# A change to a kernel

A Trainium2 kernel in raw Bass. Each change is traced through the code before it is run; then its result is given, and at the end why.

## The inputs

From the reference program:

~~~python
kernel_name = 'mk_adaln_ffn_d1_seqx_r8_489a11'
~~~

The reference program's inputs, by name, type and shape:

~~~text
x: float32 [8, 128, 256]
cond_2048: float32 [8, 256]
L0_cond_ada_w: float32 [256, 1536]
L0_cond_ada_b: float32 [1536]
L0_cond_qkv_w: float32 [256, 6144]
L0_cond_qkv_b: float32 [6144]
L0_cond_out_w: float32 [2048, 256]
L0_cond_out_b: float32 [256]
L0_cond_ffn_w1: float32 [256, 1024]
L0_cond_ffn_b1: float32 [1024]
L0_cond_ffn_w2: float32 [1024, 256]
L0_cond_ffn_b2: float32 [256]
L0_ffn_W_fc: float32 [1024, 256]
L0_ffn_W_proj: float32 [256, 1024]
~~~

## The kernel

This version passes the check below. Parts that the changes do not touch are left out, as marked.

~~~python
from contextlib import ExitStack
import concourse.bass as bass
from concourse import mybir
F32 = mybir.dt.float32
F32R = mybir.dt.float32r
BF16 = mybir.dt.bfloat16
ALU = mybir.AluOpType
ACT = mybir.ActivationFunctionType
AX = mybir.AxisListType
P = 128
B = 8
D = 256
KD = D // P
H = 16
HG = 4
NG = H // HG
SQ = 4
NQ = B // SQ
# ... lines 19 to 21 left out
UG = NQ * HG
NU = NG * UG
# ... lines 24 to 36 left out
BQ, BK, BV, BS, BO, BY = 0, 1, 2, 3, 4, 6
def adaln_block(nc, x, cond, ada_w, ada_b, qkv_w, qkv_b, out_w, out_b, ffn_w1, ffn_b1, ffn_w2, ffn_b2,
                w_fc, w_proj, out):
    ctx = ExitStack()
    with ctx:
        def sb(name, shape, dt=F32):
            return ctx.enter_context(nc.sbuf_tensor(name, shape, dt))
        def sem(name):
            return ctx.enter_context(nc.semaphore(name))
        xt = sb("xt", [P, B, D])
        xr = sb("xr", [P, B, D])
        yT = sb("yT", [P, KD, B * P])
        xfull = sb("xfull", [P, KD, TQ])
        x_hi = sb("x_hi", [P, KD, B * P], F32R)
        x_lo = sb("x_lo", [P, KD, B * P], F32R)
# ... lines 52 to 72 left out
        vals = nc.alloc_sbuf_tensor_at("vals", [P, B, HG * P], F32, offset=hid_at)
# ... lines 74 to 101 left out
        t_w = sb("t_w", [P, NG, 2 * PIECE], BF16)
        condT = sb("condT", [P, KD, B])
        bias = sb("bias", [P, NBIAS])
        ada = sb("ada", [P, NA, B])
        ident = sb("ident", [P, P])
        ident_bf = sb("ident_bf", [P, P], BF16)
        neg_half = sb("neg_half", [P, SQ])
        stats = sb("stats", [P, 2 * B, 6])
        mv = sb("mv", [P, 2 * B, 2])
        var_eps = sb("var_eps", [P, 2 * B])
        rstd = sb("rstd", [P, 2 * B])
        scratch = sb("scratch", [P, SQ])
        ones = sb("ones", [P, 2])
        root = sb("root", [P, B])
        rms_eps = sb("rms_eps", [P, 1])
        rms = sb("rms", [P, B])
        xn = prob[:, :, :, :].rearrange("p a s t -> p (a s t)").rearrange("p (s d) -> p s d", s=SQ)
        rows = t_up[:, :].bitcast(F32)
        crow, arow, brow = rows[0:B, 0:D], rows[0:NA, D:D + P], rows[0:NBIAS - NA, D + P:D + 2 * P]
        ada_w1 = hbuf[:, :, :]
        ada_w2 = t_w[:, :, :].rearrange("p g n -> p (g n)").bitcast(F32).rearrange("p (k n) -> p k n", k=KD)
        xT = xr[:, :, :].rearrange("p (k a) d -> p k (a d)", k=KD)
        raw_w1 = raw_qk[:, :, :].rearrange("p a b -> p (a b)")
        xn2 = raw_qk[:, 2:4, :].rearrange("p a b -> p (a b)").rearrange("p (s d) -> p s d", s=SQ)
# ... lines 126 to 137 left out
        w2T = wqk_lo[:, :, :].rearrange("p a b -> p (a b)")
        bank = [ctx.enter_context(nc.psum_tensor(f"bank{n}", [P, TQ], F32)) for n in range(8)]
        cond_in, arow_in, bias_in, ada1_in, ada2_in = (
            sem(n) for n in ("cond_in", "arow_in", "bias_in", "ada1_in", "ada2_in"))
        x0_in, x1_in = [sem("x0a_in"), sem("x0b_in")], sem("x1_in")
        st0_done, mv0_done, ve0_done, rstd0_done = (sem(n) for n in ("st0_done", "mv0_done", "ve0_done", "rstd0_done"))
        scale_bias = sem("scale_bias")
        wqk0_in = sem("wqk0_in")
        wqk_in, wv_in, wo_in, tern_in = sem("wqk_in"), sem("wv_in"), sem("wo_in"), sem("tern_in")
        w1_in, w2_in, out_done_dma = sem("w1_in"), sem("w2_in"), sem("out_stored")
        zeroed, ident_set, half_set = sem("zeroed"), sem("ident_set"), sem("half_set")
        small_t, small_cp = sem("small_t"), sem("small_cp")
        ada_mm, ada_ready = sem("ada_mm"), sem("ada_ready")
        st_done, mv_done, ve_done, rstd_done, xn_done, xt_done = (
# ... lines 152 to 158 stand in the diff
        w1_h, w1_l, w2_h, w2_l = (sem(n) for n in ("w1_h", "w1_l", "w2_h", "w2_l"))
        q_mm, k_mm, s_mm, t_mm, v_mm, pv_mm, out_mm = (
            sem(n) for n in ("q_mm", "k_mm", "s_mm", "t_mm", "v_mm", "pv_mm", "out_mm"))
        exp_done, p_done, v_done, o_h, o_l = (sem(n) for n in ("exp_done", "p_done", "v_done", "o_h", "o_l"))
        q0_done, k0_done, q1_done, k1_done = (sem(n) for n in ("q0_done", "k0_done", "q1_done", "k1_done"))
        p1_mm, p2_mm, p3_mm, p4_mm, p5_mm, p6_mm, p7_mm = (sem(f"p{n}_mm") for n in range(1, 8))
        p1_cp, u2_cp, u3_cp = sem("p1_cp"), sem("u2_cp"), sem("u3_cp")
        xc_raw, xc_h, xc_l = sem("xc_raw"), sem("xc_h"), sem("xc_l")
        ws_raw, ws_h, ws_l = sem("ws_raw"), sem("ws_h"), sem("ws_l")
        max_done, rinv_done, y_acc = (sem(n) for n in ("max_done", "rinv_done", "y_acc"))
        norm_done = sem("norm_done")
        t_cast, t_summed, t_scaled, t_thrd, t_cmp, t_q, t_done = (
            sem(n) for n in ("t_cast", "t_summed", "t_scaled", "t_thrd", "t_cmp", "t_q", "t_done"))
        gate_mul, gated, gt_mm, xraw_mm, xT_done = (
            sem(n) for n in ("gate_mul", "gated", "gt_mm", "xraw_mm", "xT_done"))
        f1_mm, gelu_done, h_h, h_l, f2_mm, f2_gated, x3_done = (
            sem(n) for n in ("f1_mm", "gelu_done", "h_h", "h_l", "f2_mm", "f2_gated", "x3_done"))
        wt_mm, w1T_done, w2T_done = sem("wt_mm"), sem("w1T_done"), sem("w2T_done")
        relu_done, scaled, last_done = sem("relu_done"), sem("scaled"), sem("last_done")
        z_mm, r_done, r_h, r_l, sq_done, sq_sum, sum_mm, y3_mm, fin = (
            sem(n) for n in ("z_mm", "r_done", "r_h", "r_l", "sq_done", "sq_sum", "sum_mm", "y3_mm", "fin"))
        ones_set, root_done, rms_done, eps_set = sem("ones_set"), sem("root_done"), sem("rms_done"), sem("eps_set")
        block = ctx.enter_context(nc.Block())
        qkv_v = qkv_w.rearrange("(k p) (s g n) -> g s p k n", p=P, s=3, g=NG)
        out_v = out_w.rearrange("(g a p) d -> g p a d", g=NG, a=HG)
        w2_v = ffn_w2.rearrange("(n c p) d -> n p c d", n=2, p=P)
        fc_v = w_fc.rearrange("(g n p) d -> g p n d", g=NG, p=P)
        proj_v = w_proj.rearrange("(m p) (g c) -> g p m c", p=P, g=NG)
        BE = BO + 1
        PAIR_AT = {4: 0, 0: 1, 1: 2, 2: 3}
        V_AT = {3: ((4, BQ), (5, BK), (6, BQ), (7, BE)), 5: ((0, BQ), (1, BK)), 6: ((2, BQ),), 7: ((3, BK),)}
        V_LAST = {3: ((4, BQ), (5, BK)), 4: ((6, BE),), 5: ((7, BE),)}
# ... lines 191 to 193 left out
        ON_SCALAR = (3, 5)
        BACK = ((BE, BK), (BE, BO))
        Y3 = (2, 3, 4, 5, 7, 2, 3, 6)
        V_FIRST = (BV, BO, BO + 1, BY)
        def v_count(G, b):
            return UG * G + (b + 1 if b >= SQ else UG + b + 1)
        def group_units(G, js):
            for j in js:
                yield (G, j) if j < UG else (G + 1, j - UG)
        def pair_head(G, j):
            return (G + 1, 0) if j == 4 else (G, PAIR_AT[j])
        def head(G, a):
            return HG * G + a
        def pair(G, a):
# ... lines 208 to 213 stand in the diff
            if quad == 1:
                return hid_hi[:, c, :], hid_lo[:, c, :]
            if c < 4:
                return tuple(t[:, c, :] for t in w1_chunks)
            return tuple(t[:, c % 2, :] for t in (wv_chunks if c < 6 else wo_chunks))
        @block.sync
        def _(sp):
            for h in range(2):
                s = slice(h * SQ // 2, (h + 1) * SQ // 2)
                sp.dma_start(xt[:, s, :], x[s].rearrange("b t d -> t b d")).then_inc(x0_in[h], 16)
            sp.dma_start(ada_w1, ada_w[:, 0:2 * D].rearrange("(k p) n -> p k n", p=P)).then_inc(ada1_in, 16)
            sp.wait_ge(x0_in[1], 16)
            for s in range(2):
                sp.dma_start(raw_qk[:, s * KD:(s + 1) * KD, 0:P], qkv_v[0, s][:, :, 0:P]).then_inc(wqk0_in, 16)
            sp.dma_start(raw_v[:, :, :], qkv_v[0, 2]).then_inc(wv_in, 16)
            for s in range(2):
                sp.dma_start(raw_qk[:, s * KD:(s + 1) * KD, P:HG * P], qkv_v[0, s][:, :, P:HG * P]).then_inc(wqk_in, 16)
            sp.dma_start(xt[:, SQ:B, :], x[SQ:B].rearrange("b t d -> t b d")).then_inc(x1_in, 16)
            sp.dma_start(ada_w2, ada_w[:, 2 * D:6 * D].rearrange("(k p) n -> p k n", p=P)).then_inc(ada2_in, 16)
            sp.dma_start(raw_o[:, :, :], out_v[0]).then_inc(wo_in, 16)
            sp.dma_start(raw_w2[:, :].rearrange("p (c d) -> p c d", c=NC // 2), w2_v[0]).then_inc(w2_in, 16)
            sp.dma_start(t_raw[:, 0, :].rearrange("p (n d) -> p n d", n=2), fc_v[0]).then_inc(tern_in, 16)
            sp.dma_start(t_raw[:, 1, :].rearrange("p (m c) -> p m c", m=2), proj_v[0]).then_inc(tern_in, 16)
            with sp.Fori(0, NG - 1) as G:
                sp.wait_ge(wv_l, KD * G + KD)
                sp.nop(nofuse=True)
                sp.dma_start(raw_v[:, :, :], qkv_v[bass.ds(G + 1, 1), 2].rearrange("a p k n -> p (a k) n")).then_inc(wv_in, 16)
                sp.wait_ge(wqk_l, HG * G + HG)
                sp.nop(nofuse=True)
                for s in range(2):
                    sp.dma_start(raw_qk[:, s * KD:(s + 1) * KD, :],
                                 qkv_v[bass.ds(G + 1, 1), s].rearrange("a p k n -> p (a k) n")).then_inc(wqk_in, 16)
                sp.wait_ge(wo_l, 2 * G + 2)
                sp.nop(nofuse=True)
# ... lines 248 to 254 stand in the diff
                             fc_v[bass.ds(G + 1, 1)].rearrange("g p n d -> p (g n) d")).then_inc(tern_in, 16)
# ... lines 256 to 262 stand in the diff
            sp.dma_start(raw_w2[:, :].rearrange("p (c d) -> p c d", c=NC // 2), w2_v[1]).then_inc(w2_in, 16)
            for b in (0, 1, 2, 3, 4, 5, 7):
                if b < B - 1:
                    sp.wait_ge(fin, b + 1)
                else:
                    sp.wait_ge(last_done, 1)
                sp.dma_start(out[b], xr[:, b, :]).then_inc(out_done_dma, 16)
            sp.wait_ge(out_done_dma, 16 * B)
        @block.gpsimd
        def _(pool):
            nc.gpsimd.memset(ident[:, :], 0.0).then_inc(zeroed, 1)
            nc.gpsimd.memset(neg_half[:, :], -0.5).then_inc(half_set, 1)
            pool.wait_ge(zeroed, 1)
            nc.gpsimd.affine_select(out=ident[:, :], in_=ident[:, :], compare_op=ALU.not_equal, fill=1.0,
                                    base=0, pattern=[[-1, P]], channel_multiplier=1).then_inc(ident_set, 1)
# ... lines 278 to 316 left out
            def ternary_values(G):
                pool.wait_ge(t_q, G + 1)
                dst = t_w[:, G, :] if isinstance(G, int) else t_w[:, bass.ds(G, 1), :].rearrange("p g n -> p (g n)")
# ... lines 320 to 333 left out
            def unit(G, j, last=False):
                if j == 4 and not last:
# ... lines 336 to 342 left out
                if j == 2:
                    if last:
# ... lines 345 to 347 left out
                if last:
# ... lines 349 to 358 left out
                    if j == 7:
                        pool.wait_ge(xn_done, 3)
# ... lines 361 to 381 left out
            pool.wait_ge(xn_done, 2)
# ... lines 383 to 388 left out
            with pool.Fori(0, NG - 1) as G:
# ... lines 390 to 395 left out
            for j in range(2, UG):
                unit(NG - 1, j, last=True)
            rstd_of(3)
            nc.gpsimd.memset(rms_eps[:, :], RMS_EPS).then_inc(eps_set, 1)
            pool.wait_ge(scaled, 1)
            nc.gpsimd.tensor_tensor(xr[:, B - 1, :], h2[:, 1, 0:D], xt[:, B - 1, :], ALU.add).then_inc(last_done, 1)
        @block.scalar
        def _(act):
            def hi_part(hi, raw, hi_sem):
                nc.scalar.activation(hi, raw, ACT.Copy).then_inc(hi_sem, 1)
            def wkeep_v(k, loaded):
                act.wait_ge(wv_in, loaded)
                hi_part(wv_hi[:, k, :], raw_v[:, k, :], wv_h)
            def wqk_hi_part(a, loaded, loads=wqk_in):
                act.wait_ge(loads, loaded)
                hi_part(wqk_hi[:, :, a * P:(a + 1) * P], raw_qk[:, :, a * P:(a + 1) * P], wqk_h)
            def wo_hi_part(n, loaded):
                act.wait_ge(wo_in, loaded)
# ... lines 414 to 425 stand in the diff
                hi_part(x_hi[:, 0, cols(quad)], xf[:, 0, :], xs_hi)
                act.wait_ge(mod_d, e + 1)
                hi_part(x_hi[:, 1, cols(quad)], xfull[:, 1, :], xs_hi)
# ... lines 429 to 435 stand in the diff
                    m.then_inc(full, 1)
                    act.wait_ge(full, 1)
                    hi_part(x_hi[:, k, SQ // 2 * P:SQ * P], xq0[:, k, SQ // 2 * P:SQ * P], hi)
            def biased_hi(hi, psum, at, ready, count, hi_sem):
                act.wait_ge(ready, count)
                act.nop(nofuse=True)
                nc.scalar.activation(hi, psum, ACT.Identity, bias=bias[:, bass.ds(at, 1)]).then_inc(hi_sem, 1)
            def keep_v(b, count, src=BV):
                act.wait_ge(v_mm, count)
                act.nop(nofuse=True)
                nc.scalar.activation(vals[:, b, :], bank[src][:, :], ACT.Copy).then_inc(v_done, 1)
            def scaled_k(dst, psum, a, ready, count, done):
                act.wait_ge(ready, count)
                act.nop(nofuse=True)
                nc.scalar.activation(dst, psum, ACT.Identity, bias=kbias[:, bass.ds(a, 1)], scale=SCALE).then_inc(done, 1)
            def keep_k0(a, count):
                scaled_k(kT[:, :], bank[BK][:, :], (HG * (NG - 1) if a == HG - 1 else 0) + a, k_mm, count, k0_done)
            def keep_q1(a, G, count):
                act.wait_ge(q_mm, count)
                nc.scalar.activation(q1T[:, a, :], bank[BQ][:, :], ACT.Identity,
                                     bias=bias[:, HG * G + QB + a:HG * G + QB + a + 1]).then_inc(q1_done, 1)
            def keep_k1(a, G, count):
                scaled_k(k1T[:, a, :], bank[BV][:, :], HG * G + a, k_mm, count, k1_done)
            def copy_p1(G, a):
                act.wait_ge(p1_mm, pair(G, a))
                act.nop(nofuse=True)
                nc.scalar.activation(p1, bank[BQ][:, :], ACT.Copy).then_inc(p1_cp, 1)
            def copy_u2(G, a):
                act.wait_ge(p6_mm, pair(G, a))
                act.nop(nofuse=True)
                nc.scalar.activation(u2, bank[BQ][:, :], ACT.Copy).then_inc(u2_cp, 1)
            def copy_u3(G, a):
                scaled_k(u3[:, :], bank[BQ][:, :], HG * G + a, p7_mm, pair(G, a), u3_cp)
            def pair_k0(G, a):
                scaled_k(kT[:, :], bank[BQ][:, :], HG * G + a, p4_mm, pair(G, a), k0_done)
# ... lines 471 to 475 left out
            def exps(i, j, seqs):
                for s in seqs:
                    e = nc.scalar.activation(prob[:, j % 2, s, :], bank[BS][:, s * P:(s + 1) * P], ACT.Exp,
                                             bias=negmax[:, j % 2, s:s + 1],
                                             accum_out=rowsum[:, j % 2, s:s + 1])
                if SQ - 1 in seqs:
                    e.then_inc(exp_done, 1)
            def o_hi_part(G, j):
                biased_hi(head_output(j)[0][:, :], bank[BO][:, :], HG * G + VB + j % HG, pv_mm, UG * G + j + 1, o_h)
            def before(G, j):
                return (G, j - 1) if j else (G - 1, UG - 1)
# ... lines 487 to 491 left out
                hi_part(w2_hi[:, n * TQ:(n + 1) * TQ], raw_w2[:, n % 2 * TQ:(n % 2 + 1) * TQ], w2_h)
            def cast_ternary(loaded):
                act.wait_ge(tern_in, loaded)
                nc.scalar.activation(t_bf[:, :], t_raw[:, :, :].rearrange("p a b -> p (a b)"), ACT.Copy).then_inc(t_cast, 1)
            def keep_p(i):
                act.wait_ge(t_mm, i + 1)
                nc.scalar.activation(probT[:, :, :].rearrange("p s t -> p (s t)"), bank[BV][:, :], ACT.Copy).then_inc(p_done, 1)
            def unit(G, j, last=False):
                i = UG * G + j
                pair_unit = j in PAIR_AT and not last
                if last and j >= UG - 2:
                    keep_p(i - 1)
                if j == 4 and not last:
                    for k in range(KD):
# ... lines 506 to 513 stand in the diff
                    keep_v(7, v_count(G, 7), BE)
                exps(i, j, range(2, SQ))
                if last and j == 2:
                    keep_k0(HG - 1, 7)
                    w2_hi_part(0)
                    w2_hi_part(1)
                if pair_unit:
                    copy_u3(*pair_head(G, j))
# ... lines 522 to 530 stand in the diff
                if not last:
                    if j in (5, 6, 7):
                        wqk_hi_part(WS_AT[j], 32 * G + 64)
                    if j in WS_AT:
                        ws_hi_part(G + 1, WS_AT[j])
                for b, src in vs[2:]:
                    keep_v(b, v_count(G, b), src)
                if pair_unit:
                    pair_k0(*pair_head(G, j))
                if j == 1:
                    wo_hi_part(0, 16 * G + 16)
                    cast_ternary(32 * G + 32)
                if j == 2:
                    wo_hi_part(1, 16 * G + 16)
                    if not last:
                        wqk_hi_part(0, 32 * G + 64)
                if last:
# ... lines 548 to 551 left out
            for src, at, n in ((qkv_b, QB, 3 * H), (out_b, OB, KD), (ffn_b1, F1B, NC), (ffn_b2, F2B, KD)):
                act.dma_start(brow[at - NA:at - NA + n, :], src.rearrange("(n p) -> n p", p=P)).then_inc(bias_in, 16)
            act.wait_ge(small_t, 1)
            nc.scalar.activation(condT[:, :, :], bank[7][:, 0:KD * B].rearrange("p (k b) -> p k b", k=KD), ACT.Copy).then_inc(small_cp, 1)
# ... lines 556 to 568 left out
            nc.scalar.activation(xT[:, 0, cols(0)], bank[BE][:, :], ACT.Copy).then_inc(xT_done, 1)
# ... lines 570 to 589 left out
            with act.Fori(0, NG - 1) as G:
                for g, j in group_units(G, range(2, UG + 2)):
                    unit(g, j)
            for j in range(2, UG):
                unit(NG - 1, j, last=True)
            modulate(2, SHIFT2, SCALE2, bank[0:2])
            keep_p(NU - 1)
            act.wait_ge(half_set, 1)
            nc.scalar.activation(scratch[:, :], neg_half[:, :], ACT.Gelu)
            def ffn1_gelu(quad, c):
# ... lines 600 to 605 left out
                if n == 0:
                    o_hi_part(NG - 1, UG - 1)
# ... lines 608 to 679 left out
            act.wait_ge(y3_mm, B)
            act.wait_ge(rms_done, 2)
            nc.scalar.activation(h2[:, 1, 0:D], bank[Y3[B - 1]][:, 0:D], ACT.Copy, scale=rms[:, B - 1:B]).then_inc(scaled, 1)
            act.wait_ge(fin, B - 1)
            act.dma_start(out[B - 2], xr[:, B - 2, :]).then_inc(out_done_dma, 16)
        @block.vector
        def _(dve):
            nc.vector.memset(yT[:, :, :], 0.0).then_inc(y_acc, 1)
            dve.wait_ge(ident_set, 1)
            nc.vector.tensor_copy(ident_bf[:, :], ident[:, :]).then_inc(ident_set, 1)
            def rows_of(e, s):
                if e < NQ:
                    return xt[:, e * SQ + s, :]
                return bank[BACK[e - NQ][s // 2]][:, s % 2 * D:(s % 2 + 1) * D]
# ... lines 694 to 698 left out
                for s in range(SQ):
                    m = nc.vector.bn_aggr(mv[:, e * SQ + s, :], stats[:, e * SQ + s, :])
                m.then_inc(mv_done, 1)
            def normalise(e):
                dve.wait_ge(mv_done, e)
                dve.wait_ge(rstd_done, e)
                if e == 1:
                    dve.wait_ge(xt0_done, 2 * KD)
                if e > 1:
                    dve.wait_ge(xt_done, e - 1)
                if e == NQ:
                    dve.wait_ge(w1_l, 4)
                xn_e = xn2 if e >= NQ else xn1
                for s in range(SQ):
# ... lines 713 to 718 stand in the diff
                dve.wait_ge(x0_in[h], 16)
                for s in range(s0, s0 + SQ // 2):
                    m = nc.vector.bn_stats(stats[:, s, :], xt[:, s, :])
                m.then_inc(st0_done, 1)
                dve.wait_ge(st0_done, h + 1)
                for s in range(s0, s0 + SQ // 2):
                    m = nc.vector.bn_aggr(mv[:, s, :], stats[:, s, :])
                m.then_inc(mv0_done, 1)
            def normalise_half(h):
                dve.wait_ge(mv0_done, h + 1)
                dve.wait_ge(rstd0_done, h + 1)
                for s in range(h * SQ // 2, (h + 1) * SQ // 2):
                    nc.vector.tensor_scalar(xn[:, s, :], xt[:, s, :], mv[:, s, 0:1], rstd[:, s:s + 1],
# ... lines 732 to 743 stand in the diff
                split_lo(quad, KD * e)
# ... lines 745 to 751 stand in the diff
                    m.then_inc(full, 1)
                    dve.wait_ge(full, 1)
                    nc.vector.tensor_copy(x_hi[:, k, 0:SQ // 2 * P], xq0[:, k, 0:SQ // 2 * P]).then_inc(hi, 1)
                dve.wait_ge(hi1_d, 1)
                dve.wait_ge(hi1_a, 1)
                x_lo_part(0, 1, xq0)
                dve.wait_ge(hi0_d, 1)
                dve.wait_ge(xs_hi, 1)
                x_lo_part(0, 0, xq0)
            def x_lo_part(quad, k, xf=xfull):
                nc.vector.tensor_tensor(x_lo[:, k, cols(quad)], xf[:, k, :], x_hi[:, k, cols(quad)].bitcast(F32),
                                        ALU.subtract).then_inc(xs_lo, 1)
            def split_lo(quad, count):
                for k in range(KD):
# ... lines 766 to 773 left out
            def biased(dst, src, at, done):
                nc.vector.tensor_scalar(dst, src, bias[:, at:at + 1], None, ALU.add).then_inc(done, 1)
            def keep_q0(a, G, count):
                dve.wait_ge(q_mm, count)
                biased(qT[:, :], bank[BQ][:, :], HG * G + QB + a, q0_done)
# ... lines 779 to 784 left out
            def joined(dst, src, at, part, done):
                nc.vector.scalar_tensor_tensor(out=dst, in0=src, scalar=bias[:, bass.ds(at, 1)], in1=part,
                                               op0=ALU.add, op1=ALU.add).then_inc(done, 1)
            def pair_q0(G, a):
                dve.wait_ge(p1_cp, pair(G, a))
                dve.wait_ge(p2_mm, pair(G, a))
                joined(qT[:, :], bank[BK][:, :], HG * G + QB + a, p1, q0_done)
            def pair_k1(G, a):
                dve.wait_ge(u3_cp, pair(G, a))
                dve.wait_ge(p5_mm, pair(G, a))
                nc.vector.scalar_tensor_tensor(out=k1T[:, a, :], in0=bank[BE][:, :], scalar=SCALE, in1=u3[:, :],
                                               op0=ALU.mult, op1=ALU.add).then_inc(k1_done, 1)
            def pair_q1(G, a):
                dve.wait_ge(p3_mm, pair(G, a))
                joined(q1T[:, a, :], bank[BE][:, :], HG * G + QB + a, u2, q1_done)
# ... lines 800 to 813 left out
            def o_lo_part(G, j):
                hi, lo = head_output(j)
                dve.wait_ge(o_h, UG * G + j + 1)
                nc.vector.scalar_tensor_tensor(out=lo[:, :], in0=bank[BO][:, :], scalar=bias[:, bass.ds(HG * G + VB + j % HG, 1)],
                                               in1=hi[:, :].bitcast(F32), op0=ALU.add, op1=ALU.subtract).then_inc(o_l, 1)
            def before(G, j, n):
                return (G, j - n) if j >= n else (G - 1, UG + j - n)
            def gate_y(quad):
                dve.wait_ge(y_acc, NQ * NG + quad)
# ... lines 823 to 825 left out
            def add_x(quad):
                if quad:
                    dve.wait_ge(xT1_in, 16 * KD * SQ)
# ... lines 829 to 831 left out
                for c in range(KD):
                    dve.wait_ge(gate_mul, KD * quad + c + 1)
                    nc.vector.tensor_tensor(yT[:, c, cols(quad)], yT[:, c, cols(quad)], xT[:, c, cols(quad)], ALU.add).then_inc(gated, 1)
            def accumulate(i, G, quad, last=False):
                dve.wait_ge(out_mm, i + 1)
                dve.wait_ge(y_acc, NQ * G + quad + 1)
                for c in range(KD):
                    y = yT[:, c, cols(quad)]
                    if last:
# ... lines 841 to 863 left out
            def unit(G, j, last=False):
                i = UG * G + j
                first, second = (isinstance(i, int) and i == n for n in range(2))
                pair_unit = j in PAIR_AT and not last and not first and not second
                end = last and j >= UG - 2
                if not first and not second:
                    o_lo_part(*before(G, j, 2))
                dve.wait_ge(s_mm, i + 1)
                nc.vector.tensor_reduce(negmax[:, j % 2, :], bank[BS][:, :].rearrange("p (s t) -> p s t", s=SQ),
# ... lines 873 to 875 left out
                if last and j == 3:
# ... lines 877 to 881 left out
                if last and j == UG - 1:
                    normalise(2)
                if last and j == UG - 2:
                    dve.wait_ge(gt_mm, 1)
                    stats_of(2)
                dve.wait_ge(exp_done, i + 1)
# ... lines 888 to 892 left out
                if last and j == 2:
                    keep_q0(HG - 1, NG - 1, 7)
                if j == 5:
                    accumulate(i - 2, G, 0, last)
                if last and j == 5:
# ... lines 898 to 901 left out
                if j == (2 if last else 3):
                    ternary_scale(G, free=last)
                if j == 3 and not last:
                    ternary_compare(G, 1)
                if last and j == 3:
                    dve.wait_ge(norm_done, i + 1)
                if j == (3 if last else 4):
# ... lines 909 to 918 left out
            def ada_part(n, c0, c1, src):
                dve.wait_ge(scale_bias, 1)
                dve.wait_ge(ada_mm, 1 + SQ * n)
                nc.vector.tensor_tensor(ada[:, c0:c1, :], src[:, c0 * B:c1 * B].rearrange("p (c b) -> p c b", b=B),
                                        bias[:, c0:c1].unsqueeze(2).broadcast_to([P, c1 - c0, B]), ALU.add).then_inc(ada_ready, 1)
# ... lines 924 to 926 left out
            nc.vector.tensor_copy(xT[:, 1, cols(0)], bank[BS][:, :]).then_inc(xT1_done, 1)
# ... lines 928 to 937 left out
            keep_qk1(0, 0, 3, BQ, BK)
            x_sums()
            keep_qk1(1, 0, 4, BE, BY)
# ... lines 941 to 944 left out
            keep_qk1(2, 0, 6, BE, BY)
            with dve.Fori(0, NG - 1) as G:
                for g, j in group_units(G, range(2, UG + 2)):
                    unit(g, j)
            for j in range(2, UG):
                unit(NG - 1, j, last=True)
            o_lo_part(NG - 1, UG - 2)
# ... lines 952 to 977 left out
            for c in range(NC):
                if c == 0:
                    o_lo_part(NG - 1, UG - 1)
                h_lo_part(0, c)
                if c == 1:
                    accumulate(NU - 1, NG - 1, 1, last=True)
# ... lines 984 to 1077 left out
        def _(pe):
# ... lines 1079 to 1087 left out
            def qk_products(a, G, quad, banks=(BQ, BK), last=False):
                pe.wait_ge(wqk_l, HG * G + a + 1)
                project(bank[banks[0]], 0, a, quad).then_inc(q_mm, 1)
                if last:
# ... lines 1092 to 1101 left out
            def pair_p1(G, a):
                pe.wait_ge(wqk_l, head(G, a) + 1)
                product(BQ, "raw", 0, a, "raw", (0, 0), start=True).then_inc(p1_mm, 1)
            def pair_p2(G, a):
                product(BK, "raw", 1, a, "raw", (1, 0), start=True).then_inc(p2_mm, 1)
            def pair_p6(G, a):
# ... lines 1108 to 1110 left out
                product(BQ, "sum", 1, a, "sum", 1).then_inc(p6_mm, 1)
            def pair_p5_begun(G, a):
# ... lines 1113 to 1115 left out
                nc.tensor.matmul(bank[BE][:, :], ws_hi[:, 0, s], xc_hi[:, 0, :], start=True, stop=False, skip_group_check=True)
            def pair_p5_ended(G, a):
                s = slice(a * P, (a + 1) * P)
                nc.tensor.matmul(bank[BE][:, :], ws_hi[:, 0, s], xc_lo[:, 0, :], start=False, stop=False, skip_group_check=True)
                nc.tensor.matmul(bank[BE][:, :], ws_lo[:, 0, s], xc_hi[:, 0, :], start=False, stop=True,
                                 skip_group_check=True).then_inc(p5_mm, 1)
            def pair_p7(G, a):
                pe.wait_ge(u2_cp, pair(G, a))
                product(BQ, "sum", 2, a, "sum", 2).then_inc(p7_mm, 1)
            def pair_p4(G, a):
                pe.wait_ge(u3_cp, pair(G, a))
                product(BQ, "raw", 3, a, "sum", 3).then_inc(p4_mm, 1)
            def pair_p3(G, a):
                pe.wait_ge(k1_done, head(G, a) + 1)
                product(BE, "sum", 3, a, "raw", (1, 1)).then_inc(p3_mm, 1)
# ... lines 1131 to 1134 left out
            def scores(G, j):
# ... lines 1136 to 1139 left out
                if not (isinstance(G, int) and UG * G + j == 0):
                    pe.wait_ge(exp_done, UG * G + j)
                for s in range(SQ):
                    t = slice(s * P, (s + 1) * P)
                    m = nc.tensor.matmul(bank[BS][:, t], q[:, t], k[:, t], start=True, stop=True)
                m.then_inc(s_mm, 1)
            def transpose_p(i, j):
                pe.wait_ge(norm_done, i + 1)
                for s in range(SQ):
                    m = nc.tensor.transpose(bank[BV][:, s * P:(s + 1) * P], prob[:, j % 2, s, :], ident[:, :])
                m.then_inc(t_mm, 1)
            def pv(G, j):
                a, quad = j % HG, j // HG
                pe.wait_ge(p_done, UG * G + j + 1)
                if isinstance(G, int) and UG * G + j == NU - 2:
                    pe.wait_ge(o_l, NU - 2)
                pe.wait_ge(v_done, UG * G + SQ * (quad + 1))
                for s in range(SQ):
# ... lines 1158 to 1164 stand in the diff
                    pe.wait_ge(wo_l, 2 * G + 1 + a // 2)
                    if a == 0:
                        pe.wait_ge(y_acc, NQ * G + quad + 1)
# ... lines 1168 to 1177 stand in the diff
                    out_half(G, j, c)
            def before(G, j, n):
                return (G, j - n) if j >= n else (G - 1, UG + j - n)
            def pair_unit(G, j):
                i, (g, a) = UG * G + j, pair_head(G, j)
                scores(G, j)
                if j == 4:
                    pe.wait_ge(v_done, v_count(G, 6))
                if j == 0:
                    pe.wait_ge(v_done, v_count(G - 1, 2))
                pair_p1(g, a)
                transpose_p(i - 1, (j - 1) % 2)
                if j == 0:
                    pe.wait_ge(v_done, v_count(G - 1, 3))
                pair_p2(g, a)
                pair_p6(g, a)
                pv(*before(G, j, 1))
                if j == 4:
                    pe.wait_ge(v_done, v_count(G, 7))
                pair_p5_begun(g, a)
# ... lines 1198 to 1206 stand in the diff
                scores(G, j)
                transpose_p(i - 1, (j - 1) % 2)
                if j == 3:
                    pe.wait_ge(q1_done, head(G, 3) + 1)
                if j == 5:
                    pe.wait_ge(q0_done, head(G + 1, 0) + 1)
                    pe.wait_ge(k0_done, head(G + 1, 0) + 1)
                if j > 5:
                    pe.wait_ge(v_done, v_count(G, j - 6))
                first, *others = V_AT[j]
                v_block(VG, *first)
                if others:
                    v_block(VG, *others.pop(0))
                out_product(*before(G, j, 2))
                pv(*before(G, j, 1))
# ... lines 1222 to 1230 left out
            def last_unit(j, extra=None):
                G, i = NG - 1, UG * (NG - 1) + j
# ... lines 1233 to 1236 left out
                if j == 3:
                    v_block(G, 4, BQ)
                    v_block(G, 5, BK)
                if j == 4:
                    pe.wait_ge(q1_done, head(G, 2) + 1)
                    v_block(G, 6, BE)
                if j == 5:
                    pe.wait_ge(v_done, v_count(G, 6))
                    v_block(G, 7, BE)
                if j == UG - 2:
                    pe.wait_ge(v_done, v_count(G, 5))
                    qk_products(HG - 1, G, 1, (BQ, BV), last=True)
                    extra()
                if j == UG - 2:
                    pe.wait_ge(o_l, UG * G + j - 1)
                    pv(*before(G, j, 1))
                out_product(*before(G, j, 2))
# ... lines 1254 to 1262 stand in the diff
                        pe.wait_ge(x1_in, 16)
                    else:
                        pe.wait_ge(x0_in[s // 2], 16)
                    m = nc.tensor.transpose(dst[:, s * P:(s + 1) * P], xt[:, quad * SQ + s, k * P:(k + 1) * P], ident[:, :])
                return m
            def transpose_raw(quad, dst):
                for k in range(KD):
                    m = transpose_raw_half(quad, k, dst[k])
                m.then_inc(xraw_mm, 1)
            def keep_awake(n):
                for _ in range(n):
                    nc.tensor.matmul(bank[BQ][:, 0:P], ident[:, :], ident[:, :], start=True, stop=True)
            pe.wait_ge(ident_set, 1)
            keep_awake(5)
            pe.wait_ge(cond_in, 16)
            for k in range(KD):
                m = nc.tensor.transpose(bank[7][:, k * B:(k + 1) * B], crow[:, k * P:(k + 1) * P], ident[0:B, 0:B])
            m.then_inc(small_t, 1)
            pe.wait_ge(arow_in, 16)
            nc.tensor.transpose(bank[6][:, 0:NA], arow, ident[0:NA, 0:NA]).then_inc(small_t, 1)
            def ada_product(c0, c1, w, dst):
                at = 0 if w is ada_w1 else GATE1
                for c in range(c0, c1):
                    for k in range(KD):
                        m = nc.tensor.matmul(dst[:, c * B:(c + 1) * B], w[:, k, (c - at) * P:(c - at + 1) * P],
                                             condT[:, k, :], start=k == 0, stop=k == KD - 1)
                m.then_inc(ada_mm, 1)
            def transpose_x(e, dst):
                src = xn2 if e >= NQ else xn1
                pe.wait_ge(xn_done, e + 1)
                for k in range(KD):
                    for s in range(SQ):
                        m = nc.tensor.transpose(dst[k][:, s * P:(s + 1) * P], src[:, s, k * P:(k + 1) * P], ident[:, :])
                m.then_inc(xt_done, 1)
            def transpose_first(seqs, k):
                dst = bank[6:8] if seqs[0] else (bank[BV], bank[BO])
                for s in seqs:
                    if s < SQ - 1:
                        pe.wait_ge(xn0_done, s + 1)
                    else:
# ... lines 1303 to 1315 stand in the diff
            def first_qk():
                dsts = (bank[BQ], bank[BK])
                pe.wait_ge(wqk_h, 1)
                for k in (1, 0):
                    if k:
                        pe.wait_ge(hi1_d, 1)
                        pe.wait_ge(hi1_a, 1)
                    else:
                        pe.wait_ge(hi0_d, 1)
                        pe.wait_ge(xs_hi, 1)
                    for w in (wqk_hi, wqk_lo):
                        if w is wqk_lo:
                            pe.wait_ge(wqk_l, 1)
                        for n in range(2):
# ... lines 1330 to 1332 left out
                nc.tensor.transpose(bank[4][:, 0:NBIAS - NA], brow, ident[0:NBIAS - NA, 0:NBIAS - NA]).then_inc(small_t, 1)
# ... lines 1334 to 1339 left out
            def first_values():
                for k in range(KD):
                    pe.wait_ge(wv_h, k + 1)
                    for part in (x_hi, x_lo):
                        nc.tensor.matmul(bank[BV][:, :], part[:, k, 0:P], wv_hi[:, k, :], start=k == 0 and part is x_hi, stop=False)
# ... lines 1345 to 1373 left out
            qk_products(1, 0, 1, (BE, BY))
# ... lines 1375 to 1381 left out
            qk_products(2, 0, 1, (BE, BY))
            pe.wait_ge(ada_ready, 2)
            with pe.Fori(0, NG - 1) as G:
                for g, j in group_units(G, range(2, UG + 2)):
                    unit(g, j)
            def transpose_y(quad):
                for c in range(KD):
                    pe.wait_ge(gated, KD * quad + c + 1)
                    for s in range(SQ):
                        m = nc.tensor.transpose(bank[BACK[quad][s // 2]][:, (s % 2) * D + c * P:(s % 2) * D + (c + 1) * P],
                                                yT[:, c, cols(quad, s)], ident[:, :])
                m.then_inc(gt_mm, 1)
            def transpose_y0():
                pe.wait_ge(v_done, UG * NG)
# ... lines 1396 to 1398 left out
            out_product(NG - 1, UG - 2)
# ... lines 1400 to 1432 left out
            def first_ffn1():
                for k in range(KD):
                    pe.wait_ge(xs_hi, 2 * KD + k)
                    for part in (w1_hi, w1_lo):
                        nc.tensor.matmul(bank[0][:, :], part[:, k * HID:k * HID + P], x_hi[:, k, cols(0)],
                                         start=k == 0 and part is w1_hi, stop=False)
# ... lines 1439 to 1444 left out
            for c in range(NC):
                if c:
                    ffn1(0, c)
                else:
                    first_ffn1()
                    pv(NG - 1, UG - 1)
                if c == 2:
                    out_product(NG - 1, UG - 1)
                if c == 6:
                    transpose_y(1)
                    pe.wait_ge(t_done, NG)
# ... lines 1456 to 1459 left out
            pe.wait_ge(y_acc, NQ * NG + 1)
# ... lines 1461 to 1472 left out
            def ternary1(quad, c):
# ... lines 1474 to 1476 left out
                for k in range(KD):
                    w = w1T[:, k * HID + c * P:k * HID + (c + 1) * P]
                    for part in (x_hi, x_lo):
                        m = nc.tensor.matmul(bank[n % 2][:, :], w, part[:, k, cols(quad)],
                                             start=k == 0 and part is x_hi, stop=k == KD - 1 and part is x_lo)
                m.then_inc(z_mm, 1)
            def ternary2(quad, c, seqs):
                pe.wait_ge(r_l, NC * quad + c + 1)
                for s in seqs:
                    if quad and c == 0 and s in (1, 2):
                        pe.wait_ge(fin, s)
                    for n, part in enumerate(hidden(quad, c)):
                        m = nc.tensor.matmul(bank[Y3[quad * SQ + s]][:, 0:D], part[:, s * P:(s + 1) * P], w2T[:, c * D:(c + 1) * D],
# ... lines 1490 to 1555 left out
~~~

## The check

Each version is built for the chip and then run in the instruction-level simulator with its race detector on. The run must end, and the outputs must be finite and agree with the reference within bounds. A version can fail by a data race, a semaphore race, a deadlock, NaN or inf, wrong values, a read of memory that it has not written, or a refusal by the build. The simulator fills memory that was never written with NaN and refuses most reads of bytes that still belong to an earlier tile.

## Change 1, to the kernel above

~~~diff
--- before.py
+++ after.py
@@ -152,7 +152,7 @@
             sem(n) for n in ("st_done", "mv_done", "ve_done", "rstd_done", "xn_done", "xt_done"))
         mod_a, mod_d, xs_hi, xs_lo = sem("mod_a"), sem("mod_d"), sem("xs_hi"), sem("xs_lo")
         xn0_done, xt0_done, m1_d, m1_a = sem("xn0_done"), sem("xt0_done"), sem("m1_d"), sem("m1_a")
-        xT1_in = sem("xT1_in")
+        xT1_in, xn2_done, xt2_half = sem("xT1_in"), sem("xn2_done"), sem("xt2_half")
         hi1_d, hi1_a, hi0_d, xT1_done = sem("hi1_d"), sem("hi1_a"), sem("hi0_d"), sem("xT1_done")
         wqk_h, wqk_l, wv_h, wv_l, wo_h, wo_l = (
             sem(n) for n in ("wqk_h", "wqk_l", "wv_h", "wv_l", "wo_h", "wo_l"))
@@ -208,6 +208,9 @@
             return HG * G + a - 2
         def cols(quad, s=None):
             return slice(quad * TQ, (quad + 1) * TQ) if s is None else slice((quad * SQ + s) * P, (quad * SQ + s + 1) * P)
+        def third_x(k, s):
+            at = s % 2 * P
+            return bank[((BQ, BS), (BK, BE))[s // 2][k]][:, at:at + P]
         def head_output(j):
             return (o2_hi, o2_lo) if j % 2 else (o_hi, o_lo)
         def hidden(quad, c):
@@ -248,7 +251,8 @@
                 sp.dma_start(raw_o[:, :, :], out_v[bass.ds(G + 1, 1)].rearrange("g p a d -> p (g a) d")).then_inc(wo_in, 16)
                 for k in range(KD):
                     sp.dma_start(xT[:, k, bass.ds((G + SQ) * P, P)],
-                                 x[bass.ds(G + SQ, 1), :, k * P:(k + 1) * P].rearrange("b t p -> p (b t)"), allow_slow_non_contiguous=True).then_inc(xT1_in, 16)
+                                 x[bass.ds(G + SQ, 1), :, k * P:(k + 1) * P].rearrange("b t p -> p (b t)"),
+                                 allow_slow_non_contiguous=True).then_inc(xT1_in, 16)
                 sp.wait_ge(t_cast, G + 1)
                 sp.nop(nofuse=True)
                 sp.dma_start(t_raw[:, 0, :].rearrange("p (n d) -> p n d", n=2),
@@ -256,7 +260,8 @@
                 sp.dma_start(t_raw[:, 1, :].rearrange("p (m c) -> p m c", m=2),
                              proj_v[bass.ds(G + 1, 1)].rearrange("g p m c -> p (g m) c")).then_inc(tern_in, 16)
             for k in range(KD):
-                sp.dma_start(xT[:, k, (B - 1) * P:B * P], x[B - 1, :, k * P:(k + 1) * P].rearrange("t p -> p t"), allow_slow_non_contiguous=True).then_inc(xT1_in, 16)
+                sp.dma_start(xT[:, k, (B - 1) * P:B * P], x[B - 1, :, k * P:(k + 1) * P].rearrange("t p -> p t"),
+                             allow_slow_non_contiguous=True).then_inc(xT1_in, 16)
             sp.wait_ge(wqk_l, HG * NG)
             sp.dma_start(raw_w1.rearrange("p (k n) -> p k n", k=KD), ffn_w1.rearrange("(k p) n -> p k n", p=P)).then_inc(w1_in, 16)
             sp.wait_ge(w2_l, 2)
@@ -414,12 +419,18 @@
                 hi_part(wo_hi[:, 2 * n:2 * n + 2, :], raw_o[:, 2 * n:2 * n + 2, :], wo_h)
             def modulate(e, shift, scale, src):
                 quad, xf = e % NQ, xfull
-                act.wait_ge(xt_done, e)
+                if e == NQ:
+                    act.wait_ge(xt2_half, 1)
+                else:
+                    act.wait_ge(xt_done, e)
                 act.wait_ge(ada_ready, 1 if e < NQ else 2)
                 act.wait_ge(xs_lo, KD * e)
                 for s in range(SQ):
                     b = quad * SQ + s
-                    m = nc.scalar.activation(xf[:, 0, s * P:(s + 1) * P], src[0][:, s * P:(s + 1) * P], ACT.Identity,
+                    if e == NQ and s == SQ // 2:
+                        act.wait_ge(xt_done, e)
+                    part = third_x(0, s) if e == NQ else src[0][:, s * P:(s + 1) * P]
+                    m = nc.scalar.activation(xf[:, 0, s * P:(s + 1) * P], part, ACT.Identity,
                                              bias=ada[:, shift, b:b + 1], scale=ada[:, scale, b:b + 1])
                 m.then_inc(mod_a, 1)
                 act.wait_ge(mod_a, e + 1)
@@ -429,7 +440,7 @@
             def modulate_first():
                 act.wait_ge(ada_ready, 1)
                 for k, src, full, hi in ((1, bank[7], m1_a, hi1_a), (0, bank[6], mod_a, xs_hi)):
-                    act.wait_ge(xt0_done, 2 * KD - k)
+                    act.wait_ge(xt0_done, 4 - 2 * k)
                     for b in range(SQ // 2, SQ):
                         m = nc.scalar.activation(xq0[:, k, b * P:(b + 1) * P], src[:, b * P:(b + 1) * P], ACT.Identity,
                                                  bias=ada[:, SHIFT1 + k, b:b + 1], scale=ada[:, SCALE1 + k, b:b + 1])
@@ -506,8 +517,12 @@
                         wkeep_v(k, 16 * G + 32)
                 if pair_unit:
                     copy_p1(*pair_head(G, j))
+                if last and j == 6:
+                    keep_q1(HG - 1, NG - 1, 8)
                 act.wait_ge(max_done, i + 1)
                 exps(i, j, range(2))
+                if last and j == 6:
+                    keep_k1(HG - 1, NG - 1, 8)
                 if pair_unit:
                     copy_u2(*pair_head(G, j))
                 if last and j == 5:
@@ -522,9 +537,6 @@
                 vs = (V_LAST if last else V_AT).get(j, ())
                 for b, src in vs[:0 if last and j == 5 else 2]:
                     keep_v(b, v_count(G, b), src)
-                if last and j == 6:
-                    keep_q1(HG - 1, NG - 1, 8)
-                    keep_k1(HG - 1, NG - 1, 8)
                 o_hi_part(*before(G, j))
                 if last and j == 6:
                     w2_hi_part(2)
@@ -713,6 +725,8 @@
                     n = e * SQ + s
                     m = nc.vector.tensor_scalar(xn_e[:, s, :], rows_of(e, s), mv[:, n, 0:1], rstd[:, n:n + 1],
                                                 ALU.subtract, ALU.mult)
+                    if e == NQ and s == 1:
+                        m.then_inc(xn2_done, 1)
                 m.then_inc(xn_done, 1)
             def stats_half(h):
                 s0 = h * SQ // 2
@@ -732,12 +746,18 @@
                                             ALU.subtract, ALU.mult).then_inc(xn0_done if s < SQ - 1 else xn_done, 1)
             def modulate(e, shift, scale, src):
                 quad, xf = e % NQ, xfull
-                dve.wait_ge(xt_done, e)
+                if e == NQ:
+                    dve.wait_ge(xt2_half, 1)
+                else:
+                    dve.wait_ge(xt_done, e)
                 dve.wait_ge(ada_ready, 1 if e < NQ else 2)
                 dve.wait_ge(xs_lo, KD * e)
                 for s in range(SQ):
                     b = quad * SQ + s
-                    m = nc.vector.tensor_scalar(xf[:, 1, s * P:(s + 1) * P], src[1][:, s * P:(s + 1) * P],
+                    if e == NQ and s == SQ // 2:
+                        dve.wait_ge(xt_done, e)
+                    part = third_x(1, s) if e == NQ else src[1][:, s * P:(s + 1) * P]
+                    m = nc.vector.tensor_scalar(xf[:, 1, s * P:(s + 1) * P], part,
                                                 ada[:, scale + 1, b:b + 1], ada[:, shift + 1, b:b + 1], ALU.mult, ALU.add)
                 m.then_inc(mod_d, 1)
                 dve.wait_ge(mod_d, e + 1)
@@ -745,7 +765,7 @@
             def modulate_first():
                 dve.wait_ge(ada_ready, 1)
                 for k, src, full, hi in ((1, bank[BO], m1_d, hi1_d), (0, bank[BV], mod_d, hi0_d)):
-                    dve.wait_ge(xt0_done, KD - k)
+                    dve.wait_ge(xt0_done, 3 - 2 * k)
                     for b in range(SQ // 2):
                         m = nc.vector.tensor_scalar(xq0[:, k, b * P:(b + 1) * P], src[:, b * P:(b + 1) * P],
                                                     ada[:, SCALE1 + k, b:b + 1], ada[:, SHIFT1 + k, b:b + 1], ALU.mult, ALU.add)
@@ -1158,7 +1178,7 @@
                     b, h = quad * SQ + s, slice(a * P, (a + 1) * P)
                     m = nc.tensor.matmul(bank[BO][:, s * P:(s + 1) * P], vals[:, b, h], probT[:, s, :], start=True, stop=True)
                 m.then_inc(pv_mm, 1)
-            def out_half(G, j, c, parts=(0, 1, 2)):
+            def out_half(G, j, c):
                 a, quad = j % HG, j // HG
                 if c == 0:
                     pe.wait_ge(o_l, UG * G + j + 1)
@@ -1168,10 +1188,10 @@
                 hi, lo = head_output(j)
                 w = slice(c * P, (c + 1) * P)
                 pairs = (wo_hi[:, a, w], hi), (wo_hi[:, a, w], lo), (wo_lo[:, a, w], hi)
-                for n in parts:
+                for n in range(3):
                     m = nc.tensor.matmul(bank[BY + c][:, :], pairs[n][0], pairs[n][1][:, :], start=a == 0 and n == 0,
                                          stop=a == HG - 1 and n == 2, skip_group_check=True)
-                if c == KD - 1 and 2 in parts:
+                if c == KD - 1:
                     m.then_inc(out_mm, 1)
             def out_product(G, j):
                 for c in range(KD):
@@ -1198,9 +1218,8 @@
                 pair_p7(g, a)
                 pair_p5_ended(g, a)
                 out_half(*before(G, j, 2), 0)
-                out_half(*before(G, j, 2), 1, (0,))
                 pair_p4(g, a)
-                out_half(*before(G, j, 2), 1, (1, 2))
+                out_half(*before(G, j, 2), 1)
                 pair_p3(g, a)
             def value_unit(G, j):
                 i, VG = UG * G + j, G if j == 3 else G + 1
@@ -1254,9 +1273,18 @@
                 if j != UG - 2:
                     pv(*before(G, j, 1))
                 if j == UG - 1:
-                    transpose_x(2, bank[0:2])
-                    pe.wait_ge(exp_done, NU)
+                    transpose_third()
                     transpose_p(i, j % 2)
+            def transpose_third():
+                pe.wait_ge(exp_done, NU)
+                pe.wait_ge(xn2_done, 1)
+                for s in range(SQ):
+                    if s == SQ // 2:
+                        pe.wait_ge(xn_done, 3)
+                    for k in range(KD):
+                        m = nc.tensor.transpose(third_x(k, s), xn2[:, s, k * P:(k + 1) * P], ident[:, :])
+                    if s % 2:
+                        m.then_inc(xt_done if s == SQ - 1 else xt2_half, 1)
             def transpose_raw_half(quad, k, dst):
                 for s in range(SQ):
                     if quad:
@@ -1303,13 +1331,13 @@
                         pe.wait_ge(xn_done, 1)
                     m = nc.tensor.transpose(dst[k][:, s * P:(s + 1) * P], xn[:, s, k * P:(k + 1) * P], ident[:, :])
                 m.then_inc(xt0_done, 1)
-            keep_awake(5)
-            transpose_first((0, 1), 1)
-            transpose_first((0, 1), 0)
+            keep_awake(7)
             pe.wait_ge(small_cp, 2)
             pe.wait_ge(ada1_in, 16)
             ada_product(0, GATE1, ada_w1, bank[5])
+            transpose_first((0, 1), 1)
             transpose_first((2, 3), 1)
+            transpose_first((0, 1), 0)
             transpose_first((2, 3), 0)
             pe.wait_ge(ada_ready, 1)
             transpose_raw(0, (bank[BE], bank[BS]))
~~~

### Trace

1. Hunks in the diff's order.
 - New semaphores `xn2_done`, `xt2_half`.
 - New `third_x(k, s)`, a view of banks BQ, BS, BK, BE at columns `s % 2 * P`.
 - Two `sp.dma_start` lines are rewrapped only.
 - ACT `modulate`: for e == 2 it waits `xt2_half`, then `xt_done`, and reads `third_x(0, s)`.
 - ACT `modulate_first`: waits on `xt0_done` become `4 - 2 * k`.
 - ACT last unit 6: `keep_q1` moves before the `max_done` wait, `keep_k1` between the two halves of the exps.
 - DVE `normalise`: for e == 2, s == 1 increments `xn2_done`.
 - DVE `modulate` and `modulate_first`: the mirror changes, with `3 - 2 * k`.
 - PE `out_half`: loses `parts`; the pair unit runs the whole c = 1 half after `pair_p4`.
 - PE last unit 7: `transpose_third()` replaces `transpose_x(2, bank[0:2])` and absorbs the `exp_done` wait.
 - PE start: `keep_awake(7)`, with `ada_product` ahead of all four `transpose_first` calls, now reordered.

2. Bank map. BQ..BO are 0..4, BE = 5, BY = 6. `third_x` gives s = 0,1: k=0 in bank 0, k=1 in bank 3; s = 2,3: k=0 in bank 1, k=1 in bank 5. Each uses columns 0 to 255, inside the 512. ACT reads k=0 (banks 0, 1) and DVE k=1 (banks 3, 5). Writer and readers call the same function, so positions agree. `BE` is assigned above the definition.

3. Can a transpose overwrite rows that DVE is still normalising? `rows_of(2, s)` reads `BACK[0] = (BE, BK)`: s = 0,1 from bank 5, s = 2,3 from bank 1. The first half of the transposes goes to banks 0 and 3 after `pe.wait_ge(xn2_done, 1)`, while DVE may be reading bank 1. Those banks differ, so no collision. The second half writes banks 1 and 5 after `pe.wait_ge(xn_done, 3)`, attached to the s = 3 instruction, the last reader. Closed.

4. Is bank 3 free? Its users are the scores of unit 31, read by the DVE max and the ACT exps. `pe.wait_ge(exp_done, NU)` now stands first in `transpose_third`. `exp_done` 32 comes from the s = 3 exp, after `max_done` 32. Both readers are finished. Bank 0 was last read by `keep_q1(HG - 1, NG - 1, 8)`, which ACT issues in unit 6, ahead of the unit 31 exps on a strict FIFO queue; any wait in `scores` on `q1_done` is in lines left out.

5. Does moving the exp wait ahead of the transposes deadlock? The unit 31 exps need `max_done` 32. DVE issues the reduce before `normalise(2)` in the same unit, and its `exp_done` wait comes after `normalise(2)`. ACT first runs `keep_p(30)`, needing `t_mm` 31, a transpose of the earlier unit that PE has to issue before the final block; its line is left out. Nothing PE offers inside `transpose_third` is needed by the exps. The pool's `xn_done` 3 wait is met by DVE alone. No cycle among the printed waits.

6. Counts on the half semaphores. `xt2_half` is incremented once, at s = 1; `xt_done` once, at s = 3, going from 1 to 2. `modulate(2)` waits `xt2_half` 1, then at s == 2 `xt_done` 2. `normalise(3)` waits `xt_done` 2, as before. Each increment rides on the k = 1 transpose; the Trainium skill's TensorE page states that matmuls complete in program order, and that a transpose is a matmul in transpose mode, so k = 0 is covered.

7. Can ACT and DVE reads of the first half collide with PE's second half? ACT reads bank 0, DVE bank 3, PE writes 1 and 5. They never share a bank. The PSUM page faults the same bank and quadrant, so this split is legal.

8. Who next writes banks 0, 1, 3, 5? `first_ffn1` writes bank 0 after `xs_hi` 2·KD + 0 = 4. Counting: `modulate_first` gives one on `xs_hi`, e = 1 two, so 3; the fourth is the e = 2 k = 0 cast, after ACT's reads. Its k = 1 step waits 5, which follows `mod_d` 3 and so DVE's reads of banks 3 and 5. `transpose_y(1)` writes bank 5 only at c == 6. Lines 1400 to 1432 are left out, so a write there cannot be traced.

9. Last unit 6 on ACT. Does `keep_q1`, waiting `q_mm` 8 before the exps of unit 30, block PE? PE reaches `qk_products` after `v_done` 24 + 6 = 30, given by `keep_v(5, ...)` in unit 3, 4 or 5. `extra()` and the `o_l` wait come afterwards. The k product goes to BV, whose earlier content is consumed by `keep_p(29)`, at the head of ACT's unit 6, before `keep_q1`. `keep_k1` then waits `k_mm` 8. DVE's `stats_of(2)` waits `gt_mm` from `extra()`, which needs neither unit 30 exp. Lines 1092 to 1101 are left out. Nothing shown waits on `exp_done` 31 before the products.
 The slots written are `q1T[:, 3]` and `k1T[:, 3]`; scores of unit 30 use a = 2, so no live data is overwritten.

10. The start. `xt0_done` per call: (0,1) k=1 gives 1; (2,3) k=1 gives 2; (0,1) k=0 gives 3; (2,3) k=0 gives 4. DVE waits for k=1: 3-2 = 1, reading bank BO; for k=0: 3, reading BV. ACT waits for k=1: 2, bank 7; for k=0: 4, bank 6. `dst = bank[6:8] if seqs[0] else (bank[BV], bank[BO])` matches all four. `normalise(1)` waits 4.

11. Banks 6 and 7 first hold the transposed cond and ada rows. `pe.wait_ge(small_cp, 2)` still precedes every write to them. `ada_product` writes bank 5; `transpose_raw` reuses it only after `ada_ready` 1. Could `small_cp` 2 depend on `xt0_done`? The printed readers of 1 to 4 are `modulate_first`, which itself waits `ada_ready`, and `normalise(1)`. The former is downstream of `ada_mm`, so no loop appears. The two more `keep_awake` matmuls write bank 0 on PE, ahead of `first_qk`, and nobody reads them.

12. `out_half` now does n = 0, 1, 2 in one run. Start stays `a == 0 and n == 0`; stop stays `a == HG - 1 and n == 2`, and the `out_mm` increment stays at n == 2, c == 1. `pair_p4` writes bank 0, the half writes bank 7, so the accumulation is unchanged; once per unit the count still rises by one.

13. Operands: fp32 SBUF transposes into fp32 PSUM, with ScalarE and VectorE reading PSUM singly. All are legal. Each new semaphore has one increment and fixed waits of 1.

14. Forecast: no printed line yields a fault. The riskiest access is the early transpose into bank 3 and bank 0 while DVE still normalises; `exp_done` 32 with `xn2_done` 1 closes it. The remaining doubt is the left-out lines around the feed-forward start and `qk_products`.

Verdict before the run: it passes the check (chance of passing: 84 in 100).

### Result

The version passed the check.

## Why change 1 passed

A near version failed with a data race:

~~~text
PsumBankConflict: PSUM bank conflict (core 0): DVE READ(bank0) and the earlier Activation READ(bank0) both use PSUM bank 0, partitions 0-31, and nothing orders them: the earlier instruction is Activation instruction #330 and engine DVE is only synchronized with Activation instructions through #328.
Prior Instruction I-874 : ACT Activation out=[dt.float32@xfull_set+128:[[1024, 128], [1, 128]]] in=[dt.float32@bank0_set+128:[[512, 128], [1, 128]], dt.float32@ada_set+49:[[96, 128], [1, 1]], dt.float32@ada_set+65:[[96, 128], [1, 1]], 0] func=ActivationFunctionType.Identity 
[cut]
~~~

From that version to this one:

~~~diff
--- before.py
+++ after.py
@@ -210,6 +210,6 @@
             return slice(quad * TQ, (quad + 1) * TQ) if s is None else slice((quad * SQ + s) * P, (quad * SQ + s + 1) * P)
         def third_x(k, s):
-            at = (k * SQ // 2 + s % 2) * P
-            return bank[(BQ, BE)[s // 2]][:, at:at + P]
+            at = s % 2 * P
+            return bank[((BQ, BS), (BK, BE))[s // 2][k]][:, at:at + P]
         def head_output(j):
             return (o2_hi, o2_lo) if j % 2 else (o_hi, o_lo)
@@ -726,5 +726,5 @@
                     m = nc.vector.tensor_scalar(xn_e[:, s, :], rows_of(e, s), mv[:, n, 0:1], rstd[:, n:n + 1],
                                                 ALU.subtract, ALU.mult)
-                    if e == NQ and s < SQ - 1:
+                    if e == NQ and s == 1:
                         m.then_inc(xn2_done, 1)
                 m.then_inc(xn_done, 1)
@@ -1277,10 +1277,8 @@
                     transpose_p(i, j % 2)
             def transpose_third():
+                pe.wait_ge(exp_done, NU)
+                pe.wait_ge(xn2_done, 1)
                 for s in range(SQ):
                     if s == SQ // 2:
-                        pe.wait_ge(exp_done, NU)
-                    if s < SQ - 1:
-                        pe.wait_ge(xn2_done, s + 1)
-                    else:
                         pe.wait_ge(xn_done, 3)
                     for k in range(KD):
~~~

The weakest place is the modulation of the third group. After `xt2_half`, ScalarE reads `third_x(0, s)` and VectorE reads `third_x(1, s)`, and nothing orders the two engines against each other. The rule comes from the message and from the Trainium skill's PSUM page: two engines may not use the same bank and quadrant at once, two reads included, even on disjoint columns.

The line that keeps this right is `return bank[((BQ, BS), (BK, BE))[s // 2][k]][:, at:at + P]`. It gives k = 0 banks 0 and 1, and k = 1 banks 3 and 5.

In the near version `bank[(BQ, BE)[s // 2]]` ignored k, which only moved the columns by `k * SQ // 2` blocks of `P`. Both engines therefore read bank 0 for s = 0 and 1. The message shows this: the earlier instruction is the Activation with input `bank0_set+128`, which is s = 1 of k = 0, against a DVE READ of bank 0. That the DVE instruction is the k = 1 modulation is likely, since the cut message does not print it.

Using bank 3 in the first half brings in the scores bank, so `pe.wait_ge(exp_done, NU)` now stands ahead of the whole loop instead of at `s == SQ // 2`.

The trace in hindsight. The forecast was right. Steps 2 and 7 decide it: the k = 0 and k = 1 readers get different banks. Step 4 closes the new use of bank 3. Step 14 names another access as riskiest, transposes beside the normalising; the near run failed on the ScalarE and VectorE readers instead, which step 7 had covered.

Step 9 left "in unit 3, 4 or 5" open; `V_LAST` puts `keep_v(5, ...)` in unit 3.

Steps 4, 5, 8 and 9 rest partly on left-out lines: the `scores` waits, the transpose that raises `t_mm` to 31, the stretch before `first_ffn1`, and `qk_products` with `extra()`. The pass settles those doubts for the simulator only; the chip is not run.

To carry over. When a change lets ScalarE and VectorE read freshly written PSUM side by side, work out the bank of each engine's operand for every index: disjoint columns of one bank still conflict. If the layout then moves into another bank, check that the wait for that bank's last readers precedes its first new write.
